# A change to a kernel

A Trainium2 kernel in raw Bass. Each change is traced through the code before it is run; then its result is given, and at the end why.

## The inputs

From the reference program:

~~~python
kernel_name = 'mk_decoder_postln_d1_seqx_r2_098e56'
~~~

The reference program's inputs, by name, type and shape:

~~~text
x: float32 [4, 1024, 512]
ctx_1024: float32 [4, 1024, 512]
mask_BxSxS2_ik1: int32 [4, 1024, 1024]
L0_attn_Wa: float32 [512, 16]
L0_attn_ba: float32 [16]
L0_attn_We: float32 [512, 16]
L0_attn_be: float32 [16]
L0_attn_Wi: float32 [512, 512]
L0_attn_Wo: float32 [512, 512]
L0_attn_Wv: float32 [512, 512]
L0_attn_Wout: float32 [512, 512]
L0_attn_chi: float32 [16]
L0_attn_beta_p: float32 [16]
L0_attn_iv_p: float32 [16]
L0_attn_ov_p: float32 [16]
L0_xattn_Wq: float32 [512, 512]
L0_xattn_bq: float32 [512]
L0_xattn_Wk: float32 [512, 512]
L0_xattn_bk: float32 [512]
L0_xattn_Wv: float32 [512, 512]
L0_xattn_bv: float32 [512]
L0_xattn_Wo: float32 [512, 512]
L0_xattn_bo: float32 [512]
L0_ffn_sim_matrix: float32 [512, 16]
L0_ffn_gates: float32 [16]
L0_ffn_q_proj: float32 [16, 512, 64]
L0_ffn_k_proj: float32 [16, 512, 64]
L0_ffn_v_proj: float32 [16, 512, 64]
L0_ffn_o_proj: float32 [16, 64, 512]
~~~

## The kernel

This version passes the check below. Parts that the changes do not touch are left out, as marked.

~~~python
import math
from contextlib import ExitStack
import concourse.bass as bass
from concourse import mybir
P = 128
B, S, D, H = 4, 1024, 512, 16
DH = D // H
KT = D // P
TT = S // P
CH = 512
NC_ = S // CH
HALF = TT // NC_
PAIRS = H // 2
EPS = 1e-5
SCALE = DH ** -0.5
MASKED = -57344.0 * 16384.0
ABSENT = -1e8
STACK_DMAS = 6
SLOTS = 3
PRING = 4
ALU = mybir.AluOpType
ACT = mybir.ActivationFunctionType
AX = mybir.AxisListType
# ... lines 24 to 28 left out
SLOT = (0, 1, 2, 0, 1, 2, 1, 0)
HALF_KINDS = ("Q", "K", "EX", "AP", "V", "CS", "st", "out", "xt", "xpad")
WIDE_KINDS = ("sm", "mneg", "sel", "RZ", "wpad")
CHUNKS = {"xk": KT, "wv": 2, "wk": 2, "wq": 2, "wo": 2}
MAXIMA = ((2, 3, 3, 3, 3, 3, 2, 2),) + ((2,) * 8,) * 4 + ((2, 3, 3, 3, 3, 3, 1, 0), (2, 2, 2, 2, 1, 0, 0, 0), (0,) * 8)
DIRECT = ((0, 1, 2, 7), (3, 4, 7), (3, 7), (3, 4, 7), (3, 7), (3, 4, 7), (3, 4, 7), tuple(range(TT)))
def block_parts(masked, p, kt):
    if not masked:
        return (0, 1)
    parts = (0, 1) if kt in DIRECT[p] else (0,)
    return parts + ((2,) if kt == TT - 1 and len(DIRECT[p]) < TT else ())
def pair_steps(masked, nxt):
    units = lambda p: [("sm", p, h, t) for h in range(2) for t in range(TT)]
    ahead = [m for p in range(1, 6) for m in units(p)] + units(7)[:7] + units(6) + units(7)[7:]
    norm_at = {n: (n,) for n in range(5)} if masked else {4: (0,)}
    steps = []
# ... lines 45 to 104 left out
def section_steps(masked, att, nxt):
    steps = []
    first = [("sm", 0, h, t) for h in range(2) for t in range(TT)]
    def with_maxima(units, rates):
        out = []
        for unit, rate in zip(units, rates):
            out.extend(unit)
            out.extend(first[:rate])
            del first[:rate]
        return out
# ... lines 115 to 143 left out
                steps += [("mask", TT + t)] + ([("mload", TT + t + 2)] if t < TT - 2 else [])
            steps += tail[t]
        steps += [("load", "wk", 0), ("load", "wk", 1)]
    else:
        steps += [step for some in tail for step in some]
    if att:
        if masked:
            steps.append(("bo",))
        steps += [("ct", t) for t in range(4)]
        for t in range(TT):
            if nxt and t < 2:
                steps += [("split", "wk", t), ("load", "wq", t)]
            steps.append(("out", t))
            if t + 4 < TT:
                steps.append(("ct", t + 4))
    elif nxt:
        for k in range(2):
            steps += [("split", "wk", k), ("load", "wq", k)]
    after = [("root",), ("ln", 0), ("ln", 1)] if att else []
    if nxt:
        store = [("store",)] if att else []
# ... lines 165 to 204 left out
class Section:
    def __init__(self, number, i, att, nxt, steps):
        self.number, self.i, self.att, self.nxt, self.steps = number, i, att, nxt, steps
        one = lambda b: bass.ds(b, 1)
        if number == 0:
            self.next_batch = one(0)
        elif number == 1:
            self.batch, self.next_batch = one(i), one(i + 1)
        else:
            self.batch = one(B - 1)
class Count:
    def __init__(self, lists, test):
        self.at = [{s: n for n, s in enumerate(s for s in steps if test(s))} for steps in lists]
        self.first, self.body = len(self.at[0]), len(self.at[1])
    def before(self, sec):
        if sec.number == 0:
            return 0
        if sec.number == 1:
            return sec.i * self.body + self.first
        return self.first + (B - 1) * self.body
    def upto(self, sec, step):
        n = self.at[sec.number][step] + 1
        if sec.number == 0:
            return n
        if sec.number == 1:
            return sec.i * self.body + self.first + n
        return self.first + (B - 1) * self.body + n
class Ring:
    def __init__(self, lists, kinds, size=2):
        self.size = size
        self.count = Count(lists, lambda s: s[0] in kinds)
        assert self.count.body % size == 0
    def place(self, sec, step):
        c, size = self.count, self.size
        n = c.at[sec.number][step]
        if sec.number == 0:
            return n % size, n // size
        if sec.number == 1:
            return (c.first + n) % size, sec.i * (c.body // size) + (c.first + n) // size
        n += c.first + (B - 1) * c.body
        return n % size, n // size
def attention(nc, masked, io):
    lists = [section_steps(masked, False, True), section_steps(masked, True, True), section_steps(masked, True, False)]
# ... lines 248 to 253 left out
        def __init__(self, test):
            self.at = [{s[1:]: n for n, s in enumerate(s for s in steps if test(s))}
                       for steps in numbered]
            self.first, self.body = len(self.at[0]), len(self.at[1])
# ... lines 258 to 281 left out
    gates = kind_count("EX")
    ctx = ExitStack()
    with ctx:
# ... lines 285 to 287 left out
        ctx.enter_context(nc.sbuf_tensor(f"arena{int(masked)}", [P, size], mybir.dt.uint8))
        start = -(-base // 64) * 64
        wide = {F32: 4, F32R: 4, BF16: 2, FP8: 1, I32: 4}
        def sb(name, shape, dt=F32, at=None):
            n = wide[dt]
            for k in shape[1:]:
                n *= k
            if at is None:
                at = start + used[0]
                used[0] += -(-n // 64) * 64
                assert used[0] + 64 <= size, (name, used[0], size)
            t = nc.alloc_sbuf_tensor_at(f"{name}_{int(masked)}", shape, dt, offset=at)
            place[name] = at
            return t
        place = {}
        sem = lambda n: ctx.enter_context(nc.semaphore(f"{n}_{int(masked)}"))
# ... lines 304 to 315 left out
        first = sb("first", [P, 4, S], F32R) if masked else qk
# ... lines 317 to 320 left out
        eye = sb("eye", [P, P])
# ... lines 322 to 339 left out
            bo = sb("bo", [P, D])
# ... lines 341 to 346 left out
        else:
# ... lines 348 to 355 left out
            over_dram = nc.dram_tensor("over_aperture", [B, H, S], F32).ap()
# ... lines 357 to 362 left out
        psum = lambda n, shape: ctx.enter_context(nc.psum_tensor(f"{n}_{int(masked)}", shape, F32))
# ... lines 364 to 366 left out
        const_in = sem("const_in")
# ... lines 368 to 373 left out
        stage_full = [sem(f"stage_full{b}") for b in range(2)]
# ... lines 375 to 416 left out
        CONSTS = 6 if masked else 7
        def chunk_parts(what, k):
            if what == "xk":
                return x_hi[:, k, :], x_lo[:, k, :]
            w = wkv if what in ("wv", "wk") else w0
            half = lambda part: w[:, part, 2 * k:2 * k + 2, :].rearrange("p k n -> p (k n)")
            return half(0), half(1)
        def alone(eng):
            eng.sem_inc(apart, 1)
        def wide_unit(eng, sec, step):
            b, n = wide_ring.place(sec, step)
            eng.wait_ge(wide_full[b], n + 1)
            return wides[b], wide_free[b]
        def half_unit(eng, sec, step):
            b, n = half_ring.place(sec, step)
            eng.wait_ge(half_full[b], n + 1)
            return halfs[b], half_free[b]
        def half_emptied(eng, sec, step):
            b, n = half_ring.place(sec, step)
            eng.wait_ge(half_free[b], n + 1)
        def pair_stacked(eng, sec, p, h, earlier=False):
            s = SLOT[p]
            n = stacks[s].before(sec) if earlier else stacks[s].upto(sec, ("stack", p))
            eng.wait_ge(stacked[s][h], n * (STACK_DMAS // 2 * 16))
        def row_landed(eng, sec, p, now):
            s = SLOT[p]
            eng.wait_ge(mrow_in[s], (rows[s].upto(sec, ("mneg", p)) if now else rows[s].before(sec)) * 16)
        def stage_landed(eng, sec, what, k):
            n = loads.upto(sec, ("load", what, k))
            b = (loads.at[sec.number]["load", what, k]) % 2
            eng.wait_ge(stage_full[b], (n + 1 - b) * 8 if sec.number != 1 else
                        sec.i * (loads.body * 8) + (loads.first + loads.at[1]["load", what, k] + 2 - b) // 2 * 16)
            return stage[:, b, :]
        block = ctx.enter_context(nc.Block(f"layer{int(masked)}"))
        @block.sync
        def _(sp):
            for t, src in ((eye, io["eye"]), (neg_eye, io["neg_eye"])):
                sp.dma_start(t[:, :], src).then_inc(const_in, 16)
            if masked:
                sp.dma_start(bq[:, :], io["bq"].rearrange("(g p) -> p g", p=P),
# ... lines 457 to 596 left out
            def split(raw, hi, lo):
                pool.tensor_scalar(hi, raw, 1.0, 0.0, ALU.mult, ALU.add)
                pool.drain()
                return pool.tensor_tensor(lo, raw, hi.bitcast(F32), ALU.subtract)
# ... lines 601 to 722 left out
            def parts(out, hi_l, lo_l, hi_r, lo_r):
                for k in range(KT):
                    for n, (a, b) in enumerate(((hi_l, hi_r), (hi_l, lo_r), (lo_l, hi_r))):
                        last = pe.matmul(out, a(k), b(k), start=(k == 0 and n == 0), stop=(k == KT - 1 and n == 2))
                return last
            def ones_rounds(p):
                return [(p, kt, part) for kt in range(TT) for part in block_parts(masked, p, kt) if part > 0]
            def chunks_ready(sec, what):
                done = ("split", what, CHUNKS[what] - 1)
                if fast(sec.number, what):
                    pe.wait_ge(lo_ready, los.upto(sec, done))
                else:
                    pe.wait_ge(pool_split, pool_splits.upto(sec, done))
# ... lines 736 to 879 left out
        def _(act):
            act.wait_ge(const_in, 16 * CONSTS)
            def run(sec):
                for step in sec.steps:
# ... lines 884 to 1018 left out
                    elif kind == "xt":
# ... lines 1020 to 1022 left out
                        act.activation(xts[c][:, :, t % HALF * P:(t % HALF + 1) * P],
                                       bank[:, :].rearrange("p (k n) -> p k n", k=KT), ACT.Copy).then_inc(free, 1)
                        if t % HALF == HALF - 1:
                            act.drain().then_inc(xt_ready, 1)
# ... lines 1027 to 1046 left out
        def _(dve):
            dve.memset(acc[:, :, :], 0.0)
            dve.sem_inc(stored, 1)
            dve.wait_ge(const_in, 16 * CONSTS)
            if masked:
                dve.memset(ones[:, :], 1.0)
# ... lines 1053 to 1090 left out
            def layer_norm(tiles):
                for q in tiles:
                    dve.tensor_scalar(y[:, q, :], y[:, q, :], mv[:, q, 0:1], rstd[:, q:q + 1],
                                      ALU.subtract, ALU.mult).then_inc(x_ready, 1)
            def turn_weights(n):
                if n == 0:
# ... lines 1097 to 1125 left out
            def run(sec):
                for step in sec.steps:
                    kind = step[0]
                    if kind in ("K", "Q") and step[1] == 0:
# ... lines 1130 to 1136 left out
                        if masked:
                            dve.scalar_tensor_tensor(out=first[:, at + 1, part], in0=bank[:, :],
                                                     scalar=(bq if kind == "Q" else bk)[:, 0:1],
                                                     in1=first[:, at, part].bitcast(F32), op0=ALU.add,
                                                     op1=ALU.subtract).then_inc(free, 1)
                        else:
                            dve.tensor_tensor(first[:, at + 1, part], bank[:, :], first[:, at, part].bitcast(F32),
                                              ALU.subtract).then_inc(free, 1)
                        dve.drain().then_inc(lo_ready, 1)
                    elif kind == "xs":
# ... lines 1147 to 1164 left out
                    elif kind == "mask":
# ... lines 1166 to 1173 left out
                        dve.tensor_scalar(mask[:, t, :], mstage[:, n % 2, :], 0, fill,
                                          ALU.is_equal, ALU.mult, saturate=False).then_inc(mstage_free, 1)
                    elif kind == "V":
                        t = step[1]
# ... lines 1178 to 1186 left out
                    elif kind == "EX":
# ... lines 1188 to 1192 left out
                        if c == 0 and sec.att:
                            dve.wait_ge(over_sent, sections.before(sec) * 16)
                            alone(dve)
                        dve.wait_ge(gate_exp, gates.upto(sec, step))
                        alone(dve)
                        over = over_gate[:, c * CH:(c + 1) * CH]
# ... lines 1199 to 1297 left out
                            root(sec, 1, ("root",))
                        layer_norm(range(HALF + 2 * n, HALF + 2 * n + 2))
            run(Section(0, None, False, True, lists[0]))
            with dve.Fori(0, B - 1) as i:
                run(Section(1, i, True, True, lists[1]))
            run(Section(2, None, True, False, lists[2]))
WS, WK = 2, 2
E = 16
HD = 64
WIDE = E * HD
FK = WIDE // P
RING = 8
INV = HD ** -0.5
BANK_KINDS = ("lg", "p", "turn", "out", "score", "prob_t", "pv", "mixed_t", "pad")
def key_halves(t):
    return range(1 if t < HALF else NC_)
def token_slot(g, tile):
    two, one, now, nxt, after = (tile(n) for n in range(g - 2, g + 3))
    keys = key_halves(one[1]) if one else ()
    order = [
        ("load", after), ("split", nxt), ("square", nxt),
        ("p", now, 0), ("turn", one), ("out", two), ("p", now, 1),
        *[("score", one, c) for c in keys],
        ("norm_root", nxt), ("var_root", two), ("p", now, 2), ("ln", two), ("p", now, 3),
        *[("prob_t", one, c) for c in keys],
        ("lg", nxt), ("p", now, 4), ("pv", one), ("store", two), ("p", now, 5), ("mixed_t", one, 0), ("mixed_t", one, 1),
        ("route", nxt),
    ]
    return [step for step in order if step[1]]
def token_sections():
    opening = lambda n: (1, n) if n >= 0 else None
    inner = lambda n: (n // TT, n % TT)
    closing = lambda n: (0, n) if n < TT else None
    first = [("load", (1, 0)), ("w", 0), ("w", 1), ("load", (1, 1)), ("split", (1, 0)), ("square", (1, 0)),
             ("lg", (1, 0)), ("norm_root", (1, 0)), ("route", (1, 0))]
    for step in token_slot(0, opening) + token_slot(1, opening):
        if step[0] == "p" and step[1] == (1, 0) and step[2]:
            first += [("w", 2 * step[2]), ("w", 2 * step[2] + 1)]
        if step[0] == "p" and step[1] == (1, 1) and step[2] < 4:
            first.append(("w", 12 + step[2]))
        first.append(step)
    body = [step for g in range(2, TT + 2) for step in token_slot(g, inner)]
    body += [("pad", n) for n in range(-sum(step[0] in BANK_KINDS for step in body) % RING)]
    return first, body, [step for g in range(2, TT + 2) for step in token_slot(g, closing)]
def expert_layer(nc, io):
    lists = [list(steps) for steps in token_sections()]
    ring = Ring(lists, BANK_KINDS, RING)
    ctx = ExitStack()
    with ctx:
# ... lines 1347 to 1349 left out
        ctx.enter_context(nc.sbuf_tensor("arena_e", [P, size], mybir.dt.uint8))
        def sb(name, shape, dt=F32):
            n = 4
            for k in shape[1:]:
                n *= k
            at = start + used[0]
            used[0] += -(-n // 64) * 64
            assert used[0] + 64 <= size, (name, used[0], size)
            return nc.alloc_sbuf_tensor_at(f"{name}_e", shape, dt, offset=at)
        sem = lambda n: ctx.enter_context(nc.semaphore(f"{n}_e"))
        w_in = sb("w_in", [P, 6, 2, KT, CH], F32R)
        w_out = sb("w_out", [P, 2, FK, D], F32R)
        w_stage = sb("w_stage", [P, WS, WK, CH])
        x_raw = sb("x_raw", [P, 2, KT, P])
        x = sb("x", [P, 2, 2, KT, P], F32R)
        y = sb("y", [P, TT, D])
        weighted = sb("weighted", [P, 2, 2 * CH])
        qk = sb("qk", [P, 2, 2, HD])
        v = sb("v", [P, TT, HD])
# ... lines 1369 to 1373 left out
        mixed_t = sb("mixed_t", [P, 2, FK, P], F32R)
        eye = sb("eye", [P, P])
        causal = sb("causal", [P, P])
        lower = sb("lower", [P, E, E])
        beats = sb("beats", [P, E, E])
        sim_raw = sb("sim_raw", [P, KT, E])
        sim_sq = sb("sim_sq", [P, KT, E])
        sim = sb("sim", [P, 2, KT, E], F32R)
        ones = sb("ones", [P, P])
        norm = sb("norm", [P, 4, E])
        gates = sb("gates", [P, E])
        lg = sb("lg", [P, E])
        pick = sb("pick", [P, E])
        rw = sb("rw", [P, TT, E])
        small = sb("small", [P, 8])
        sums = sb("sums", [P, TT])
        root = sb("root", [P, TT])
        junk = sb("junk", [P, D])
        nmax = sb("nmax", [P, 2, 2])
# ... lines 1393 to 1395 left out
        mv = sb("mv", [P, TT, 2])
        sd = sb("sd", [P, TT])
        rstd = sb("rstd", [P, TT])
        tmp = sb("tmp", [P, TT])
        bank_of = [ctx.enter_context(nc.psum_tensor(f"work{b}_e", [P, CH], F32)) for b in range(RING)]
        const_in = sem("const_in")
        setup = sem("setup")
        apart = sem("apart")
        norm_sem = sem("norm_sem")
        work_full = [sem(f"work_full{b}") for b in range(RING)]
        work_free = [sem(f"work_free{b}") for b in range(RING)]
        stage_full = [sem(f"stage_full{b}") for b in range(WS)]
        stage_free = sem("stage_free")
        w_hi = sem("w_hi")
        w_ready = sem("w_ready")
        x_in = [sem(f"x_in{b}") for b in range(2)]
        y_in = [sem(f"y_in{b}") for b in range(2)]
        x_hi = sem("x_hi")
        x_ready = sem("x_ready")
        squared = sem("squared")
# ... lines 1416 to 1428 left out
        var_ready = sem("var_ready")
        rstd_ready = sem("rstd_ready")
        y_ready = sem("y_ready")
        stored = sem("stored")
        w_chunks = [w_in[:, w, :, k:k + WK, :] for w in range(6) for k in range(0, KT, WK)]
        w_chunks += [w_out[:, :, k:k + WK, :] for k in range(0, FK, WK)]
        keys = lambda t, c: min(CH, (t + 1) * P - c * CH)
        scored = lambda t: sum(len(key_halves(q)) for q in range(t))
        def token_tile(sec, tile):
            if sec.number == 0:
                return tile[1]
            if sec.number == 1:
                return sec.i * TT + (tile[0] * TT + tile[1])
            return (B - 1) * TT + tile[1]
        def score_no(sec, tile, c):
            n = scored(tile[1]) + c
            if sec.number == 0:
                return n
            if sec.number == 1:
                return sec.i * scored(TT) + (tile[0] * scored(TT) + n)
            return (B - 1) * scored(TT) + n
        def full(eng, sec, step):
            b, n = ring.place(sec, step)
            eng.wait_ge(work_full[b], n + 1)
            return bank_of[b], work_free[b]
        def alone(eng):
            eng.sem_inc(apart, 1)
        block = ctx.enter_context(nc.Block("experts"))
        @block.sync
        def _(sp):
            for t, src in ((eye, io["eye"]), (causal, io["causal"])):
                sp.dma_start(t[:, :], src).then_inc(const_in, 16)
            sp.dma_start(sim_raw[:, :, :], io["sim"].rearrange("(k p) e -> p k e", p=P)).then_inc(const_in, 16)
            sp.dma_start(gates[:, :], io["gates"].partition_broadcast(P)).then_inc(const_in, 16)
            sp.dma_start(lower[:, :, :], io["lower"].partition_broadcast(P)).then_inc(const_in, 16)
            def run(sec):
                for step in sec.steps:
                    kind = step[0]
                    if kind == "load":
                        tile = step[1]
                        t = tile[1]
                        n = token_tile(sec, tile)
                        batch = sec.next_batch if tile[0] else sec.batch
                        if sec.number or t >= 2:
                            sp.wait_ge(x_ready, n - 1)
                            alone(sp)
                        if sec.number:
                            sp.wait_ge(stored, n * 16 - (4 * 16 - 1))
                            alone(sp)
                        sp.dma_start(x_raw[:, t % 2, :, :], io["src_t"][batch, :, t * P:(t + 1) * P]
                                     .rearrange("b (k p) s -> p (b k) s", p=P)).then_inc(x_in[t % 2], 16)
                        sp.dma_start(y[:, t, :], io["res"][batch, t * P:(t + 1) * P, :]
                                     .rearrange("b p d -> (b p) d")).then_inc(y_in[t % 2], 16)
                    elif kind == "w":
                        n = step[1]
                        if n >= WS:
                            sp.wait_ge(stage_free, n - WS + 1)
                        w, k = n // (KT // WK), n % (KT // WK) * WK
                        if w < 6:
                            src = io[("wq", "wk", "wv")[w // 2]][k * P:(k + WK) * P, (w % 2) * CH:(w % 2 + 1) * CH]
                        else:
                            k = (n - 6 * KT // WK) * WK
                            src = io["wo"][k * P:(k + WK) * P, :]
                        sp.dma_start(w_stage[:, n % WS, :, :], src.rearrange("(k p) n -> p k n", p=P))\
                          .then_inc(stage_full[n % WS], 16)
                    elif kind == "store":
                        t = step[1][1]
                        sp.wait_ge(y_ready, token_tile(sec, step[1]) + 1)
                        alone(sp)
                        sp.dma_start(io["out"][sec.batch, t * P:(t + 1) * P, :].rearrange("b p d -> (b p) d"), y[:, t, :])\
                          .then_inc(stored, 16)
            run(Section(0, None, False, True, lists[0]))
            with sp.Fori(0, B - 1) as i:
                run(Section(1, i, True, True, lists[1]))
            run(Section(2, None, True, False, lists[2]))
            sp.wait_ge(stored, 1 + B * TT * 16)
        @block.gpsimd
        def _(pool):
            pool.sem_inc(stored, 1)
            def run(sec):
                for step in sec.steps:
                    kind = step[0]
                    if kind == "split":
                        b = step[1][1] % 2
                        pool.wait_ge(x_hi, token_tile(sec, step[1]) + 1)
                        alone(pool)
                        pool.tensor_tensor(x[:, b, 1, :, :], x_raw[:, b, :, :], x[:, b, 0, :, :].bitcast(F32), ALU.subtract)
                        pool.drain().then_inc(x_ready, 1)
                    elif kind == "p" and step[2] % 2:
                        _, tile, w = step
                        t = tile[1]
                        pool.wait_ge(weighted_in, token_tile(sec, tile) * 3 + (w // 2 + 1))
                        alone(pool)
                        buf = weighted[:, (3 * t + w // 2) % 2, :]
                        for n in (CH, CH // 2, CH // 4):
                            pool.tensor_tensor(buf[:, 0:n], buf[:, 0:n], buf[:, n:2 * n], ALU.add)
                            pool.drain()
                        dst = qk[:, t % 2, w // 2, :] if w < 4 else v[:, t, :]
                        pool.tensor_tensor(dst, buf[:, 0:HD], buf[:, HD:2 * HD], ALU.add)
                        pool.drain().then_inc(summed, 1)
                    elif kind == "ln":
                        t = step[1][1]
                        pool.wait_ge(rstd_ready, token_tile(sec, step[1]) + 1)
                        alone(pool)
                        pool.tensor_scalar(y[:, t, :], y[:, t, :], mv[:, t, 0:1], rstd[:, t:t + 1],
                                           ALU.subtract, ALU.mult)
                        pool.drain().then_inc(y_ready, 1)
            run(Section(0, None, False, True, lists[0]))
            with pool.Fori(0, B - 1) as i:
                run(Section(1, i, True, True, lists[1]))
            run(Section(2, None, True, False, lists[2]))
        @block.tensor
        def _(pe):
            pe.wait_ge(setup, 1)
            pe.wait_ge(norm_sem, 1)
            for k in range(KT):
                last = pe.matmul(bank_of[0][:, 0:E], ones[:, :], sim_sq[:, k, :], start=(k == 0), stop=(k == KT - 1))
            last.then_inc(norm_sem, 1)
            pe.wait_ge(norm_sem, 5)
            def parts(out, hi_l, lo_l, hi_r, lo_r, tiles=KT):
                for k in range(tiles):
                    for n, (a, b) in enumerate(((hi_l, hi_r), (hi_l, lo_r), (lo_l, hi_r))):
                        last = pe.matmul(out, a(k), b(k), start=(k == 0 and n == 0),
                                         stop=(k == tiles - 1 and n == 2))
                return last
            def run(sec):
                for step in sec.steps:
# ... lines 1556 to 1570 left out
                    elif kind == "p":
                        w = step[2]
                        if sec.number == 0 and t == 0:
                            pe.wait_ge(w_ready, (w + 1) * KT // WK)
                        last = parts(bank[:, :], lambda k: x[:, t % 2, 0, k, :], lambda k: x[:, t % 2, 1, k, :],
                                     lambda k: w_in[:, w, 0, k, :], lambda k: w_in[:, w, 1, k, :])
# ... lines 1577 to 1586 left out
                    elif kind == "prob_t":
                        c = step[2]
                        pe.wait_ge(prob_ready, score_no(sec, tile, c) + 1)
                        for j in range(keys(t, c) // P):
                            last = pe.transpose(bank[:, j * P:(j + 1) * P], prob[:, c * CH + j * P:c * CH + (j + 1) * P],
# ... lines 1592 to 1605 left out
                    elif kind == "out":
                        if sec.number == 1 and t == 0:
                            pe.wait_ge(w_ready, len(w_chunks))
                            alone(pe)
                        pe.wait_ge(lo_ready, number * 2 + 2)
# ... lines 1611 to 1620 left out
        def _(act):
# ... lines 1622 to 1625 left out
            act.drain().then_inc(norm_sem, 1)
            def run(sec):
                for step in sec.steps:
                    kind = step[0]
                    if kind == "w":
                        n = step[1]
                        act.wait_ge(stage_full[n % WS], 16 * (n // WS + 1))
                        act.activation(w_chunks[n][:, 0, :, :], w_stage[:, n % WS, :, :], ACT.Copy).then_inc(w_hi, 1)
                        continue
                    if kind == "pad":
                        bank, free = full(act, sec, step)
                        alone(act)
                        act.drain().then_inc(free, 1)
                        continue
# ... lines 1640 to 1642 left out
                    if kind == "split":
                        act.wait_ge(x_in[t % 2], (number + (2 - t % 2)) * 8)
                        alone(act)
                        if sec.number or t >= 2:
                            act.wait_ge(weighted_in, number * 3 - 3)
                            alone(act)
                        act.activation(x[:, t % 2, 0, :, :], x_raw[:, t % 2, :, :], ACT.Copy).then_inc(x_hi, 1)
                    elif kind == "square":
                        act.wait_ge(y_in[t % 2], (number + (2 - t % 2)) * 8)
                        alone(act)
                        act.activation(junk[:, :], y[:, t, :], ACT.Square, accum_out=sums[:, t:t + 1])
                        act.drain().then_inc(squared, 1)
                    elif kind == "norm_root":
                        act.wait_ge(squared, number + 1)
                        alone(act)
                        act.activation(root[:, t:t + 1], sums[:, t:t + 1], ACT.Sqrt)
# ... lines 1659 to 1669 left out
                    elif kind == "turn":
                        bank, free = full(act, sec, step)
                        alone(act)
                        act.activation(q_t[:, :], bank[0:HD, 0:P], ACT.Copy)
                        act.activation(k_t[:, t * P:(t + 1) * P], bank[0:HD, P:2 * P], ACT.Copy).then_inc(free, 1)
                        act.drain().then_inc(turned_in, 1)
                    elif kind == "score":
# ... lines 1677 to 1685 left out
                    elif kind == "prob_t":
# ... lines 1687 to 1689 left out
                        act.activation(prob_t[:, c * 4:c * 4 + keys(t, c) // P, :].rearrange("p k n -> p (k n)"),
                                       bank[:, 0:keys(t, c)], ACT.Copy).then_inc(free, 1)
                        if c == key_halves(t)[-1]:
                            act.drain().then_inc(prob_t_ready, 1)
# ... lines 1694 to 1700 left out
            with act.Fori(0, B - 1) as i:
                run(Section(1, i, True, True, lists[1]))
            run(Section(2, None, True, False, lists[2]))
        @block.vector
        def _(dve):
            dve.memset(ones[:, :], 1.0)
            dve.wait_ge(const_in, 16 * 5)
            dve.tensor_tensor(sim_sq[:, :, :], sim_raw[:, :, :], sim_raw[:, :, :], ALU.mult)
            dve.drain().then_inc(setup, 1)
            dve.engine_nop().then_inc(norm_sem, 1)
            dve.wait_ge(norm_sem, 2)
            dve.tensor_copy(norm[:, 0, :], bank_of[0][:, 0:E])
            dve.tensor_scalar(gates[:, :], gates[:, :], -87.0, None, ALU.max)
            dve.drain().then_inc(norm_sem, 1)
            dve.wait_ge(norm_sem, 4)
            def better_root(out, sq, root_, hold):
                dve.tensor_scalar(root_, root_, 1e-12, None, ALU.max)
                dve.drain()
                dve.reciprocal(hold, root_)
                dve.drain()
                dve.tensor_tensor(hold, hold, sq, ALU.mult)
                dve.drain()
                dve.tensor_tensor(hold, hold, root_, ALU.add)
                dve.drain()
                dve.tensor_scalar(out, hold, 0.5, 1e-12, ALU.mult, ALU.max)
                dve.drain()
# ... lines 1727 to 1732 left out
            dve.drain()
            dve.reciprocal(gates[:, :], norm[:, 2, :])
            dve.tensor_copy(sim[:, 0, :, :], sim_sq[:, :, :])
            dve.drain()
            dve.tensor_tensor(sim[:, 1, :, :], sim_sq[:, :, :], sim[:, 0, :, :].bitcast(F32), ALU.subtract)
            dve.drain().then_inc(norm_sem, 1)
            def route(sec, step, number, t):
                dve.wait_ge(rooted, number + 1)
                alone(dve)
                better_root(small[:, 1:2], sums[:, t:t + 1], root[:, t:t + 1], small[:, 2:3])
                dve.reciprocal(small[:, 1:2], small[:, 1:2])
                bank, free = full(dve, sec, ("lg", step[1]))
                alone(dve)
                dve.drain()
                dve.scalar_tensor_tensor(out=lg[:, :], in0=bank[:, 0:E], scalar=small[:, 1:2], in1=gates[:, :],
                                         op0=ALU.mult, op1=ALU.subtract).then_inc(free, 1)
                dve.drain()
                me = lg[:, :].unsqueeze(2).to_broadcast([P, E, E])
                other = lg[:, :].unsqueeze(1).to_broadcast([P, E, E])
                weight = rw[:, t, :]
                dve.tensor_tensor(beats[:, :, :], other, me, ALU.is_equal)
                dve.drain()
                dve.tensor_tensor(beats[:, :, :], beats[:, :, :], lower[:, :, :], ALU.mult)
                dve.drain()
                dve.tensor_reduce(weight, beats[:, :, :], AX.X, ALU.add)
                dve.drain()
                dve.tensor_tensor(beats[:, :, :], other, me, ALU.is_gt)
                dve.drain()
                dve.tensor_reduce(pick[:, :], beats[:, :, :], AX.X, ALU.add)
                dve.drain()
                dve.tensor_tensor(weight, weight, pick[:, :], ALU.add)
                dve.tensor_scalar(lg[:, :], lg[:, :], 0.0, None, ALU.max)
                dve.drain()
                dve.tensor_reduce(small[:, 3:4], lg[:, :], AX.X, ALU.max)
                dve.drain()
                dve.tensor_scalar(pick[:, :], lg[:, :], small[:, 3:4], None, ALU.subtract)
                dve.drain().then_inc(pick_in, 1)
                dve.tensor_scalar(small[:, 4:5], small[:, 3:4], 0.0, None, ALU.is_le)
                dve.tensor_scalar(lg[:, :], lg[:, :], 0.0, None, ALU.is_gt)
                dve.drain()
                dve.tensor_scalar(weight, weight, 2.0, small[:, 4:5], ALU.is_lt, ALU.mult)
                dve.drain()
                dve.tensor_tensor(weight, weight, lg[:, :], ALU.add)
                dve.wait_ge(pick_out, number + 1)
                alone(dve)
                dve.drain()
                dve.tensor_tensor(weight, weight, pick[:, :], ALU.mult)
                dve.drain()
                dve.tensor_reduce(small[:, 5:6], weight, AX.X, ALU.add)
                dve.drain()
                dve.reciprocal(small[:, 6:7], small[:, 5:6])
                dve.drain()
                dve.tensor_scalar(weight, weight, small[:, 6:7], None, ALU.mult)
                dve.drain()
            def run(sec):
                for step in sec.steps:
                    kind = step[0]
                    if kind == "w":
                        n = step[1]
                        w = w_chunks[n]
                        dve.wait_ge(w_hi, n + 1)
                        dve.tensor_tensor(w[:, 1, :, :], w_stage[:, n % WS, :, :], w[:, 0, :, :].bitcast(F32),
                                          ALU.subtract).then_inc(stage_free, 1)
                        dve.drain().then_inc(w_ready, 1)
                        continue
                    if kind == "pad":
                        continue
                    tile = step[1]
                    t = tile[1]
                    number = token_tile(sec, tile)
                    if kind == "route":
                        route(sec, step, number, t)
                    elif kind == "p":
                        w = step[2]
                        bank, free = full(dve, sec, step)
                        alone(dve)
                        if w % 2 == 0 and (sec.number or 3 * t + w // 2 >= 2):
                            dve.wait_ge(summed, number * 3 + (w // 2 - 1))
                            alone(dve)
# ... lines 1812 to 1835 left out
                    elif kind == "pv":
                        bank, free = full(dve, sec, step)
                        alone(dve)
                        last_c = key_halves(t)[-1]
                        dve.wait_ge(prob_ready, score_no(sec, tile, last_c) + 1)
                        alone(dve)
                        over = rtot[:, t % 2:t % 2 + 1]
# ... lines 1843 to 1892 left out
def constants():
    import numpy as np
    eye = np.eye(P, dtype=np.float32)
    sign = np.where(np.arange(P) % DH < DH // 2, 1.0, -1.0).astype(np.float32).reshape(P, 1)
    return {"eye": eye, "neg_eye": -eye, "sign": sign,
            "causal": np.where(np.arange(P)[None, :] > np.arange(P)[:, None], np.float32(-1e30), np.float32(0)),
            "lower": np.tril(np.ones((E, E), np.float32), -1)}
def turned(a, axes):
    import numpy as np
    return np.ascontiguousarray(np.transpose(a, axes))
def program(nc, ins, out):
    scratch = lambda name, shape: nc.dram_tensor(name, shape, F32).ap()
# ... lines 1905 to 1908 left out
        wv=ins["L0_attn_Wv"], wo=ins["L0_attn_Wout"], wo_swapped=ins["Wout_swapped"],
        wo_turned=scratch("wo_turned", [D, D]), wa=ins["L0_attn_Wa"], we=ins["L0_attn_We"], ba=ins["L0_attn_ba"],
        be=ins["L0_attn_be"], beta=ins["L0_attn_beta_p"], iv=ins["L0_attn_iv_p"], ov=ins["L0_attn_ov_p"],
# ... lines 1912 to 1919 left out
        wk=ins["k_proj_t"], wv=ins["v_proj_t"], wo=ins["o_proj"], out=out, eye=ins["eye"],
        causal=ins["causal"], lower=ins["lower"]))
def kernel(**inputs):
# ... lines 1923 to 1942 left out
    ins = {name: nc.dram_tensor(name, a.shape, mybir.dt.from_np(a.dtype), kind="ExternalInput").ap()
           for name, a in arrays.items()}
    out = nc.dram_tensor("out", (B, S, D), F32, kind="ExternalOutput").ap()
# ... lines 1946 to 1949 left out
~~~

## The check

Each version is built for the chip and then run in the instruction-level simulator with its race detector on. The run must end, and the outputs must be finite and agree with the reference within bounds. A version can fail by a data race, a semaphore race, a deadlock, NaN or inf, wrong values, a read of memory that it has not written, or a refusal by the build. The simulator fills memory that was never written with NaN and refuses most reads of bytes that still belong to an earlier tile.

## Change 1, to the kernel above

~~~diff
--- before.py
+++ after.py
@@ -147,9 +147,11 @@
     else:
         steps += [step for some in tail for step in some]
     if att:
-        if masked:
+        if masked and nxt:
             steps.append(("bo",))
         steps += [("ct", t) for t in range(4)]
+        if masked and not nxt:
+            steps.append(("bo",))
         for t in range(TT):
             if nxt and t < 2:
                 steps += [("split", "wk", t), ("load", "wq", t)]
@@ -1301,7 +1303,7 @@
             with dve.Fori(0, B - 1) as i:
                 run(Section(1, i, True, True, lists[1]))
             run(Section(2, None, True, False, lists[2]))
-WS, WK = 2, 2
+WK = 2
 E = 16
 HD = 64
 WIDE = E * HD
@@ -1320,7 +1322,7 @@
         *[("score", one, c) for c in keys],
         ("norm_root", nxt), ("var_root", two), ("p", now, 2), ("ln", two), ("p", now, 3),
         *[("prob_t", one, c) for c in keys],
-        ("lg", nxt), ("p", now, 4), ("pv", one), ("store", two), ("p", now, 5), ("mixed_t", one, 0), ("mixed_t", one, 1),
+        ("lg", nxt), ("p", now, 4), ("raw", nxt), ("pv", one), ("store", two), ("p", now, 5), ("mixed_t", one, 0), ("mixed_t", one, 1),
         ("route", nxt),
     ]
     return [step for step in order if step[1]]
@@ -1328,11 +1330,11 @@
     opening = lambda n: (1, n) if n >= 0 else None
     inner = lambda n: (n // TT, n % TT)
     closing = lambda n: (0, n) if n < TT else None
-    first = [("load", (1, 0)), ("w", 0), ("w", 1), ("load", (1, 1)), ("split", (1, 0)), ("square", (1, 0)),
-             ("lg", (1, 0)), ("norm_root", (1, 0)), ("route", (1, 0))]
+    first = [("load", (1, 0)), ("w", 0), ("w", 1), ("split", (1, 0)), ("square", (1, 0)), ("w", 2),
+             ("lg", (1, 0)), ("norm_root", (1, 0)), ("w", 3), ("raw", (1, 0)), ("route", (1, 0)), ("load", (1, 1))]
     for step in token_slot(0, opening) + token_slot(1, opening):
-        if step[0] == "p" and step[1] == (1, 0) and step[2]:
-            first += [("w", 2 * step[2]), ("w", 2 * step[2] + 1)]
+        if step[0] == "p" and step[1] == (1, 0) and 0 < step[2] < 5:
+            first += [("w", 2 * step[2] + 2), ("w", 2 * step[2] + 3)]
         if step[0] == "p" and step[1] == (1, 1) and step[2] < 4:
             first.append(("w", 12 + step[2]))
         first.append(step)
@@ -1359,7 +1361,8 @@
         sem = lambda n: ctx.enter_context(nc.semaphore(f"{n}_e"))
         w_in = sb("w_in", [P, 6, 2, KT, CH], F32R)
         w_out = sb("w_out", [P, 2, FK, D], F32R)
-        w_stage = sb("w_stage", [P, WS, WK, CH])
+        w_in_raw = nc.alloc_sbuf_tensor_at("w_in_raw_e", [P, 6, 2, KT, CH], F32, offset=start)
+        w_out_raw = nc.alloc_sbuf_tensor_at("w_out_raw_e", [P, 2, FK, D], F32, offset=start + 4 * 6 * 2 * KT * CH)
         x_raw = sb("x_raw", [P, 2, KT, P])
         x = sb("x", [P, 2, 2, KT, P], F32R)
         y = sb("y", [P, TT, D])
@@ -1383,6 +1386,7 @@
         norm = sb("norm", [P, 4, E])
         gates = sb("gates", [P, E])
         lg = sb("lg", [P, E])
+        lg_raw = sb("lg_raw", [P, E])
         pick = sb("pick", [P, E])
         rw = sb("rw", [P, TT, E])
         small = sb("small", [P, 8])
@@ -1399,13 +1403,13 @@
         tmp = sb("tmp", [P, TT])
         bank_of = [ctx.enter_context(nc.psum_tensor(f"work{b}_e", [P, CH], F32)) for b in range(RING)]
         const_in = sem("const_in")
+        sim_in = sem("sim_in")
         setup = sem("setup")
         apart = sem("apart")
         norm_sem = sem("norm_sem")
         work_full = [sem(f"work_full{b}") for b in range(RING)]
         work_free = [sem(f"work_free{b}") for b in range(RING)]
-        stage_full = [sem(f"stage_full{b}") for b in range(WS)]
-        stage_free = sem("stage_free")
+        w_landed = [sem(f"w_landed{n}") for n in range(4)]
         w_hi = sem("w_hi")
         w_ready = sem("w_ready")
         x_in = [sem(f"x_in{b}") for b in range(2)]
@@ -1432,6 +1436,8 @@
         stored = sem("stored")
         w_chunks = [w_in[:, w, :, k:k + WK, :] for w in range(6) for k in range(0, KT, WK)]
         w_chunks += [w_out[:, :, k:k + WK, :] for k in range(0, FK, WK)]
+        w_raws = [w_in_raw[:, w, 1, k:k + WK, :] for w in range(6) for k in range(0, KT, WK)]
+        w_raws += [w_out_raw[:, 1, k:k + WK, :] for k in range(0, FK, WK)]
         keys = lambda t, c: min(CH, (t + 1) * P - c * CH)
         scored = lambda t: sum(len(key_halves(q)) for q in range(t))
         def token_tile(sec, tile):
@@ -1456,11 +1462,8 @@
         block = ctx.enter_context(nc.Block("experts"))
         @block.sync
         def _(sp):
-            for t, src in ((eye, io["eye"]), (causal, io["causal"])):
-                sp.dma_start(t[:, :], src).then_inc(const_in, 16)
-            sp.dma_start(sim_raw[:, :, :], io["sim"].rearrange("(k p) e -> p k e", p=P)).then_inc(const_in, 16)
-            sp.dma_start(gates[:, :], io["gates"].partition_broadcast(P)).then_inc(const_in, 16)
-            sp.dma_start(lower[:, :, :], io["lower"].partition_broadcast(P)).then_inc(const_in, 16)
+            sp.dma_start(sim_raw[:, :, :], io["sim"].rearrange("(k p) e -> p k e", p=P)).then_inc(sim_in, 16)
+            sp.dma_start(gates[:, :], io["gates"].partition_broadcast(P)).then_inc(sim_in, 16)
             def run(sec):
                 for step in sec.steps:
                     kind = step[0]
@@ -1475,29 +1478,38 @@
                         if sec.number:
                             sp.wait_ge(stored, n * 16 - (4 * 16 - 1))
                             alone(sp)
+                        elif t >= 2:
+                            sp.wait_ge(squared, n - 1)
                         sp.dma_start(x_raw[:, t % 2, :, :], io["src_t"][batch, :, t * P:(t + 1) * P]
                                      .rearrange("b (k p) s -> p (b k) s", p=P)).then_inc(x_in[t % 2], 16)
                         sp.dma_start(y[:, t, :], io["res"][batch, t * P:(t + 1) * P, :]
                                      .rearrange("b p d -> (b p) d")).then_inc(y_in[t % 2], 16)
                     elif kind == "w":
-                        n = step[1]
-                        if n >= WS:
-                            sp.wait_ge(stage_free, n - WS + 1)
-                        w, k = n // (KT // WK), n % (KT // WK) * WK
-                        if w < 6:
-                            src = io[("wq", "wk", "wv")[w // 2]][k * P:(k + WK) * P, (w % 2) * CH:(w % 2 + 1) * CH]
-                        else:
-                            k = (n - 6 * KT // WK) * WK
-                            src = io["wo"][k * P:(k + WK) * P, :]
-                        sp.dma_start(w_stage[:, n % WS, :, :], src.rearrange("(k p) n -> p k n", p=P))\
-                          .then_inc(stage_full[n % WS], 16)
+                        continue
                     elif kind == "store":
                         t = step[1][1]
                         sp.wait_ge(y_ready, token_tile(sec, step[1]) + 1)
                         alone(sp)
                         sp.dma_start(io["out"][sec.batch, t * P:(t + 1) * P, :].rearrange("b p d -> (b p) d"), y[:, t, :])\
                           .then_inc(stored, 16)
-            run(Section(0, None, False, True, lists[0]))
+            def weights(chunks):
+                for n in chunks:
+                    if n >= 8 and n % 2 == 0:
+                        sp.wait_ge(w_landed[n // 2 % 4], 32)
+                    w, k = n // (KT // WK), n % (KT // WK) * WK
+                    if w < 6:
+                        src = io[("wq", "wk", "wv")[w // 2]][k * P:(k + WK) * P, (w % 2) * CH:(w % 2 + 1) * CH]
+                    else:
+                        k = (n - 6 * KT // WK) * WK
+                        src = io["wo"][k * P:(k + WK) * P, :]
+                    sp.dma_start(w_raws[n], src.rearrange("(k p) n -> p k n", p=P))\
+                      .then_inc(w_landed[n // 2 % 4], 16)
+            run(Section(0, None, False, True, lists[0][:1]))
+            for t, src in ((eye, io["eye"]), (causal, io["causal"])):
+                sp.dma_start(t[:, :], src).then_inc(const_in, 16)
+            sp.dma_start(lower[:, :, :], io["lower"].partition_broadcast(P)).then_inc(const_in, 16)
+            weights(range(len(w_chunks)))
+            run(Section(0, None, False, True, lists[0][1:]))
             with sp.Fori(0, B - 1) as i:
                 run(Section(1, i, True, True, lists[1]))
             run(Section(2, None, True, False, lists[2]))
@@ -1545,6 +1557,7 @@
                 last = pe.matmul(bank_of[0][:, 0:E], ones[:, :], sim_sq[:, k, :], start=(k == 0), stop=(k == KT - 1))
             last.then_inc(norm_sem, 1)
             pe.wait_ge(norm_sem, 5)
+            pe.wait_ge(const_in, 16 * 3)
             def parts(out, hi_l, lo_l, hi_r, lo_r, tiles=KT):
                 for k in range(tiles):
                     for n, (a, b) in enumerate(((hi_l, hi_r), (hi_l, lo_r), (lo_l, hi_r))):
@@ -1629,8 +1642,8 @@
                     kind = step[0]
                     if kind == "w":
                         n = step[1]
-                        act.wait_ge(stage_full[n % WS], 16 * (n // WS + 1))
-                        act.activation(w_chunks[n][:, 0, :, :], w_stage[:, n % WS, :, :], ACT.Copy).then_inc(w_hi, 1)
+                        act.wait_ge(w_landed[n // 2 % 4], 32 * (n // 8 + 1))
+                        act.activation(w_chunks[n][:, 0, :, :], w_raws[n], ACT.Copy).then_inc(w_hi, 1)
                         continue
                     if kind == "pad":
                         bank, free = full(act, sec, step)
@@ -1704,7 +1717,7 @@
         @block.vector
         def _(dve):
             dve.memset(ones[:, :], 1.0)
-            dve.wait_ge(const_in, 16 * 5)
+            dve.wait_ge(sim_in, 16 * 2)
             dve.tensor_tensor(sim_sq[:, :, :], sim_raw[:, :, :], sim_raw[:, :, :], ALU.mult)
             dve.drain().then_inc(setup, 1)
             dve.engine_nop().then_inc(norm_sem, 1)
@@ -1736,16 +1749,15 @@
             dve.drain()
             dve.tensor_tensor(sim[:, 1, :, :], sim_sq[:, :, :], sim[:, 0, :, :].bitcast(F32), ALU.subtract)
             dve.drain().then_inc(norm_sem, 1)
+            dve.wait_ge(const_in, 16 * 3)
             def route(sec, step, number, t):
                 dve.wait_ge(rooted, number + 1)
                 alone(dve)
                 better_root(small[:, 1:2], sums[:, t:t + 1], root[:, t:t + 1], small[:, 2:3])
                 dve.reciprocal(small[:, 1:2], small[:, 1:2])
-                bank, free = full(dve, sec, ("lg", step[1]))
-                alone(dve)
-                dve.drain()
-                dve.scalar_tensor_tensor(out=lg[:, :], in0=bank[:, 0:E], scalar=small[:, 1:2], in1=gates[:, :],
-                                         op0=ALU.mult, op1=ALU.subtract).then_inc(free, 1)
+                dve.drain()
+                dve.scalar_tensor_tensor(out=lg[:, :], in0=lg_raw[:, :], scalar=small[:, 1:2], in1=gates[:, :],
+                                         op0=ALU.mult, op1=ALU.subtract)
                 dve.drain()
                 me = lg[:, :].unsqueeze(2).to_broadcast([P, E, E])
                 other = lg[:, :].unsqueeze(1).to_broadcast([P, E, E])
@@ -1791,8 +1803,8 @@
                         n = step[1]
                         w = w_chunks[n]
                         dve.wait_ge(w_hi, n + 1)
-                        dve.tensor_tensor(w[:, 1, :, :], w_stage[:, n % WS, :, :], w[:, 0, :, :].bitcast(F32),
-                                          ALU.subtract).then_inc(stage_free, 1)
+                        dve.tensor_tensor(w[:, 1, :, :], w_raws[n], w[:, 0, :, :].bitcast(F32),
+                                          ALU.subtract)
                         dve.drain().then_inc(w_ready, 1)
                         continue
                     if kind == "pad":
@@ -1802,6 +1814,11 @@
                     number = token_tile(sec, tile)
                     if kind == "route":
                         route(sec, step, number, t)
+                    elif kind == "raw":
+                        bank, free = full(dve, sec, ("lg", tile))
+                        alone(dve)
+                        dve.tensor_copy(lg_raw[:, :], bank[:, 0:E]).then_inc(free, 1)
+                        dve.drain()
                     elif kind == "p":
                         w = step[2]
                         bank, free = full(dve, sec, step)
~~~

### Trace

1. The hunks in order.
 - `section_steps`: in the last masked section, `("bo",)` moves from before to after `("ct", 0..3)`.
 - `WS` and `w_stage` go. `w_in_raw` and `w_out_raw` are F32 views over `w_in` and `w_out`.
 - A `("raw", nxt)` step and a `lg_raw` buffer appear. `first` is reordered: w 2 and 3 come earlier, load (1,1) later.
 - Semaphores: `stage_full` and `stage_free` go; `sim_in` and `w_landed[0..3]` come.
 - Sync: constants split over two semaphores, `weights()` issued ahead, a new `squared` wait.
 - Tensor and vector: `const_in` waits of 48. ACT and DVE read `w_raws[n]`. `route` reads `lg_raw` rather than the bank.

2. `bo`. The set of steps in each list is unchanged, only one position moves, and it still precedes every `("out", t)`. `"bo"` and `"ct"` are in neither `HALF_KINDS` nor `WIDE_KINDS`, so those two rings keep their places. Other counts take positions from the same lists that all engines run. The handlers of `bo` and `ct` are left out, so nothing printed shows a fault here.

3. Do the raw views cover the right bytes? `w_in` is the first `sb` call, at `start + used[0]`. The initial `used` is in left-out lines; the view at `start` agrees if it is zero. `w_in` takes 4·6·2·4·512 = 98304 bytes, a multiple of 64, so `w_out` begins at start + 98304, which is exactly the offset given. Shapes match, so `w_raws[n]` is the low half (`part 1`) of `w_chunks[n]`. Chunks 0 to 11 are w_in and 12 to 15 w_out (FK = 8, four chunks).

4. Who writes and reads a low half? The DMA lands raw weights there; ACT copies them to part 0 and raises `w_hi`; DVE waits `w_hi >= n + 1`, reads part 1 and part 0, and writes part 1 in place. Could the in-place subtraction overwrite unread input? Input and output have the same start and pattern, and per the Trainium skill an fp32 `tensor_tensor` has no two-port mode, so each element is read before its own result is written. ACT's read is finished because `w_hi` is attached to that activation. PE reads after `w_ready`, raised by the drain. DVE needs no separate wait for the DMA: ACT's wait precedes `w_hi`. That closes.

5. `w_landed` counts. Chunks 0,1 use semaphore 0; 2,3 use 1; 6,7 use 3; 8,9 use 0 again; 14,15 use 3. ACT at n=0 waits 32·1, which needs both DMAs of the pair. Could chunk 8 supply part of that 32? Sync at n=8 waits `w_landed[0] >= 32` first, so 8 and 9 are issued only after 0 and 1 have landed. At n=8 ACT waits 64, n=15 waits 64 on semaphore 3, guarded at n=14. The skill warns that two DMAs in flight on one semaphore make intermediate values meaningless; here only the full sum of a pair is awaited. No ambiguous increment remains.

6. Weight order. `first` has w 0,1,2,3, then before p(1,0) steps 1 to 4: 4,5; 6,7; 8,9; 10,11; then 12 to 15 before p(1,1) steps 0 to 3. All sixteen, ascending. PE at p waits `2(w+1)`: p0 needs 2, p1 needs 4, p5 needs 12, and DVE has passed those chunks before it waits for the same bank. `out` needs 16, all made in section 0. No cycle.

7. Sync order. load (1,0) has no wait, then the three constants, then weights whose only waits are on DMA landings, then the rest. load (1,1) follows without any wait, so the ACT split of tile 1 is fed. load (1,2) waits `x_ready >= 1` and `squared >= 1`; load (1,3) waits 2 and 2. ACT's square of tiles 0 and 1 stands ahead of what these loads feed, so they progress. The new wait also orders tile 0's `y_in[0]` landing before tile 2 adds to that semaphore. It is an `elif`, section 0 only; later sections keep their former waits.

8. Constants. `sim_in >= 32` covers `sim_raw` and `gates`, the only two that DVE reads before its `const_in >= 48`. `lower` is first read in `route`, after it. PE's first matmuls use `ones` and `sim_sq`, covered by `setup`; `eye` follows its wait of 48. Three DMAs of 16 meet 48. Do ACT or Pool depend on the old order? Printed Pool lines read no constant; ACT's opening four lines are left out.

9. `raw`. PE writes the `lg` bank; DVE at `raw` waits `work_full`, copies `[P, 16]` fp32 from PSUM and raises `free` once, as the old `scalar_tensor_tensor` did. `"raw"` is not in `BANK_KINDS`, so places and pads are unchanged. Within a slot PE runs lg, p4, then pv; DVE runs p4, raw, then pv: the bank is filled before it is awaited and freed sooner. First trip: raw (1,0) then route (1,0); slot g: raw nxt, then route nxt; in the last three closing slots `nxt` is None and both vanish.

10. Is `lg_raw` safe with one buffer? The writer and reader are both DVE. A drain follows the copy, another stands before the read, and a drain after the read precedes the next `raw`. Removing `full` from `route` loses only the bank wait, now in `raw`; `rooted` stays. In the `raw` branch `alone` follows the register-valued wait as elsewhere.

11. Resources. SBUF loses 2·2·512·4 = 8192 bytes and gains 64. Semaphores grow by two, with about fifty named ones in this layer against the 256 on the core, of which some are reserved.

12. Forecast. The riskiest new access is the DMA into the low half of `w_in` followed by the in-place subtraction; it is closed by `dve.wait_ge(w_hi, n + 1)` behind ACT's `w_landed` wait, and by the sync guard at `n >= 8`. No failure follows from the printed lines; residual doubt sits in the hidden `bo` handler and ACT opening. A pass is expected.

Verdict before the run: it passes the check (chance of passing: 82 in 100).

### Result

The version failed with a semaphore race.

~~~text
SemaphoreRace: SP (I-20731) increments semaphore 233:y_in0_e from 32 to 48 and is not ordered after Activation (I-24637)'s wait for it >= 32, which can be met by SP (I-20695) (incremented it to 32) and also by this update: on hardware the wait may pass after either.
~~~

## Trying a fix

The message sets SP's increment of `y_in0` from 32 to 48 against Activation's wait for 32. Even tiles raise it: tile 0 to 16, tile 2 to 32, tile 4 to 48. The wait is the `square` of tile 2, (2 + 2) * 8. Tile 4's load in section 1 waits for `x_ready` 3, which proves only split 2, and for `stored` 4 * 16 - 63 = 1. Neither follows square 2 or tile 2's `y` landing. The removed `sp.wait_ge(stage_free, n - WS + 1)` ordered this: at chunk 15 it needed chunk 13, which ACT converted after square 2. The new `squared` wait stops at section 0. Tile 5 onward needs `stored` of tile n - 4, likely behind square n - 1. So `squared` 3 is needed once, before SP's loop, where it delays no opening load.

~~~diff
--- before.py
+++ after.py
@@ -1511,4 +1511,6 @@
             weights(range(len(w_chunks)))
             run(Section(0, None, False, True, lists[0][1:]))
+            sp.wait_ge(squared, 3)
+            alone(sp)
             with sp.Fori(0, B - 1) as i:
                 run(Section(1, i, True, True, lists[1]))
~~~

`squared` reaches 3 only after ACT has passed its wait for 32 and squared tile 2, so tile 4's increment is ordered after that wait. ACT needs only tiles 0 to 2 and the weights to get there, all issued before the new wait, so no cycle forms. Later increments of `squared` likely come from ACT alone and in order. The remaining risk is a second ordering that `stage_free` gave in a left-out line, or wrong values hidden by this race. Chance of passing: 86 in 100.

The patched version passed the check.

The run confirms that ordering SP's loop behind the third `squared` clears the race; the patched version was not run on a chip. It cures the fault; tile 4's load can no longer start before that square. A wait for `squared` at n - 1 in the `load` branch of every section should also serve. "Tile 5 onward needs `stored` of tile n - 4" is false: n * 16 - 63 is 17 at n = 5, so tile n - 5, in the slot of square n - 2. What that store follows on ACT, and who else raises `squared`, were guesses at left-out lines. "ACT needs only tiles 0 to 2 and the weights" leaves out the constants, which PE and DVE wait for; SP issues them before the new wait too.

## Why change 1 failed

The rule behind the message: an increment that a wait did not count must be ordered after the wait or after the increments it counted. The Trainium skill's DMA page names the harm: with two DMAs in flight on one semaphore, a wait can pass before the earlier has landed, so a chip could square stale bytes. Before the change, SP's stage waits for the last weight chunks supplied the order.

The trace in hindsight. Step 7 went wrong: "It is an `elif`, section 0 only; later sections keep their former waits." The waits written at the load were kept, but the deleted stage waits had ordered SP too. Step 1 listed `stage_free` as gone, yet no step asked what else it ordered.

The trace stopped its hand run at load (1,3). Putting n = 4 into the printed lines leaves no wait on tile 2's `square`, and the slot order prints `("split", nxt), ("square", nxt)`. Step 7 had even seen that `squared` orders `y_in[0]` for tile 2, so the same question for tile 4 was at hand; the patched version answers it with one wait before SP's loop.

Step 5's semaphore work holds, but covers `w_landed` alone. Step 12's "No failure follows" falls with step 7.

To carry over. When a change deletes an engine's waits, list what they ordered for everything that the engine issues later, and compute the remaining waits for the first trip of the next section, where a primed counter such as `stored` may hold nothing back.
